# A change to a kernel

A Trainium2 kernel in raw Bass. Each change is traced through the code before it is run; then its result is given, and at the end why.

## The inputs

From the reference program:

~~~python
kernel_name = 'mk_adj_ffn_d1_adj_r2_2343b5'
~~~

The reference program's inputs, by name, type and shape:

~~~text
x: float32 [2048, 512]
adj: float32 [2048, 2048]
L0_gnn_W: float32 [8, 512, 64]
L0_gnn_a1: float32 [8, 64]
L0_gnn_a2: float32 [8, 64]
L0_gnn_W1: float32 [256, 512]
L0_gnn_b1: float32 [256]
L0_gnn_W2: float32 [128, 256]
L0_gnn_b2: float32 [128]
L0_gnn_W3: float32 [256, 128]
L0_gnn_b3: float32 [256]
L0_gnn_W4: float32 [512, 256]
L0_gnn_b4: float32 [512]
L0_ffn_gate_W: float32 [512, 8]
L0_ffn_gate_b: float32 [8]
L0_ffn_expert_W: float32 [8, 512, 512]
L0_ffn_expert_b: float32 [8, 512]
~~~

## The kernel

This version passes the check below. Parts that the changes do not touch are left out, as marked.

~~~python
from contextlib import ExitStack
import concourse.bass as bass
from concourse import mybir
ALU = mybir.AluOpType
ACT = mybir.ActivationFunctionType
AX = mybir.AxisListType
F32 = mybir.dt.float32
F32R = mybir.dt.float32r
BF16 = mybir.dt.bfloat16
RMAX = bass.bass_isa.ReduceOp.max
P = 128
N = 2048
F = 512
H = 8
D = 64
DX = D + 1
NT = N // P
KF = F // P
CH = 512
NC = N // CH
TC = CH // P
E = 8
# ... lines 23 to 31 left out
NS = (TOPK * N + E * (P - 1)) // P
XR = 3
STEEP = float(2 ** 64)
def layer_kernel(nc, x, adj_t, w, a1, a2, w1, b1, w2, b2, w3, b3, w4, b4,
                 gate_w, gate_b, expert_w, expert_b, ident, head_pick, before, route, prefix, out):
    with ExitStack() as whole:
# ... lines 38 to 68 left out
        with ExitStack() as st:
# ... lines 70 to 94 left out
            x_in = [sem(f"x_in{k}") for k in range(NC)]
# ... lines 96 to 102 left out
            wh_done, wh_out, rows_done, rows_out = sem("wh_done"), sem("wh_out"), sem("rows_done"), sem("rows_out")
# ... lines 104 to 106 left out
            with nc.Block() as block:
                @block.sync
                def _(sp):
# ... lines 110 to 116 left out
                    for k in range(1, NC):
# ... lines 118 to 124 left out
                def _(pool):
# ... lines 126 to 130 left out
                    def deviation(k):
# ... lines 132 to 136 left out
                    deviation(0)
                    pool.wait_ge(w_in, 16)
                    pool.wait_ge(a_in_s, 32)
                    for i in range(2):
                        pool.tensor_tensor(wa_prod[:, i], w_raw[:], a_in[:, i:i + 1, :].broadcast_to([P, KF, F]), ALU.mult).then_inc(wa_step, 1)
                        if i == 0:
                            deviation(1)
                    for k in range(2, NC):
                        deviation(k)
# ... lines 146 to 151 left out
                def _(dve):
# ... lines 153 to 205 left out
                    for k in range(1, NC):
                        cut_lo(k)
                        if k + 1 < NC:
                            normalise(k + 1)
                        if k + 2 < NC:
# ... lines 211 to 229 left out
                def _(act):
# ... lines 231 to 241 left out
                    def rows_copy(k):
                        here = slice(k * CH, (k + 1) * CH)
                        act.wait_ge(rows_done, k + 1)
                        act.activation(rows[:, here], p_rows[:], ACT.Copy).then_inc(rows_out, 1)
                        act.wait_ge(rows_out, k + 1)
# ... lines 247 to 259 left out
                    for k in range(NC):
# ... lines 261 to 264 left out
                        if k + 1 < NC:
                            cut_hi(k + 1)
                        if k == NC - 1:
# ... lines 268 to 275 left out
                def _(pe):
                    pe.wait_ge(id_in, 16)
                    def turn(k):
                        for u in range(TC):
                            pe.wait_ge(xn_done, k * TC + u + 1)
                            for f in range(KF):
                                mm = pe.transpose(p_x[:, f, u * P:(u + 1) * P],
                                                  xn[:, u, f * P:(f + 1) * P], id_sb[:])
                                if u == TC - 1:
                                    mm.then_inc(xt_done, 1)
                    def wh(k, tiles):
                        for u in tiles:
                            if k * TC + u >= 2:
                                pe.wait_ge(wh_out, k * TC + u - 1)
                            for f in range(KF):
# ... lines 291 to 293 left out
                                mm = pe.matmul(p_wh[:, u % 2, :], lo, w_hi[:, f, :], start=False, stop=(f == KF - 1))
                            mm.then_inc(wh_done, 1)
                    def logits(k):
                        if k:
                            pe.wait_ge(rows_out, k)
                        for n, (l, r) in enumerate([(wa_hi, xt_hi), (wa_hi, xt_lo), (wa_lo, xt_hi)]):
                            for f in range(KF):
                                mm = pe.matmul(p_rows[:], l[:, f, :], r[:, k % 2, f, :], start=(n + f == 0), stop=(n == 2 and f == KF - 1))
                        mm.then_inc(rows_done, 1)
                    turn(0)
                    pe.wait_ge(wlo_done, 1)
                    for k in range(NC):
# ... lines 306 to 309 left out
                        if k + 1 < NC:
                            turn(k + 1)
                        else:
                            pe.wait_ge(rows_out, NC)
                            for t in range(NT):
                                mm = pe.transpose(p_sd[:, t, :], rows[:, t * P:(t + 1) * P], id_sb[0:2 * H, 0:2 * H])
                            mm.then_inc(sd_done, 1)
# ... lines 317 to 321 left out
        with ExitStack() as st:
# ... lines 323 to 339 left out
            with nc.Block() as block:
# ... lines 341 to 346 left out
                def _(pe):
                    pe.wait_ge(ones_s, 1)
                    for t in range(NT):
                        mm = pe.matmul(p_cs[:], ones[:], num[:, t, :, 0:D], start=(t == 0), stop=(t == NT - 1))
                    mm.then_inc(cs_done, 1)
# ... lines 352 to 390 left out
        RB = 2
        HT = NG * TC
        with ExitStack() as st:
# ... lines 394 to 407 left out
            DXX = 2 * PARTS * DX
# ... lines 409 to 432 left out
            def heads(eng, body):
                with eng.Fori(0, NC // 2) as cc:
# ... lines 435 to 438 left out
            with nc.Block() as block:
                @block.sync
                def _(sp):
                    for c in range(1, NC):
# ... lines 443 to 446 left out
                def _(pool):
# ... lines 448 to 450 left out
                    for c in range(NC):
                        if c >= 1 and c < NC - 1:
                            pool.wait_ge(m0_ready, c * H * NG + NG)
                        for h in range(H):
                            if c < NC - 1:
# ... lines 456 to 458 left out
                            if c * H + h < NC * H - 1:
                                scale_head(pool, c * H + h, c, h, h % 2)
                @block.scalar
                def _(act):
# ... lines 463 to 479 left out
                    heads(act, body)
                    evacuate(NC * H)
                @block.vector
                def _(dve):
                    dve.sem_inc(m0_ready, NG)
                    dve.memset(fill[:], 0.0).then_inc(fill_s, 1)
                    def evacuate(n, hb):
                        dve.wait_ge(sums_used, n + 1)
                        for i in range(HALF, TC):
                            dve.wait_ge(tiles_done, n * HT + TC + i + 1)
                            dve.tensor_reduce(sums[:, 1 - hb, i], p_acc[:, i, 0:DXX].rearrange("p (m k d) -> p m d k", m=2, k=PARTS),
                                              AX.X, ALU.add).then_inc(acc_read, 1)
                    def body(n, c, h, hb, cb):
                        dve.wait_ge(conv_done, c * (NT // 2) + 1)
                        for g in range(NG):
                            edges = adj_bf[:, cb, g * JG:(g + 1) * JG, :]
                            dve.wait_ge(relu_done, (n * NG + g) * JG + (2 * NG + 1) * JG)
                            dve.tensor_tensor(m1[:, g], m1[:, g], edges, ALU.min).then_inc(m1_ready, 1)
                            dve.wait_ge(tiles_done, (n * NG + g) * TC + TC)
                            dve.wait_ge(m1_ready, n * NG + g + 1)
                            dve.tensor_tensor(m0[:, g % RB], edges, m1[:, g], ALU.subtract).then_inc(m0_ready, 1)
                            if g == 0:
                                evacuate(n, hb)
                    heads(dve, body)
                    evacuate(NC * H, 0)
                    dve.wait_ge(sums_used, NC * H + 2)
                    scale_head(dve, NC * H - 1, NC - 1, H - 1, (H - 1) % 2)
                @block.tensor
                def _(pe):
                    pe.sem_inc(m1_used, NG)
                    pe.sem_inc(tiles_done, TC)
                    pe.matmul(p_s[:, 0, :], pick[:, 0, :], s_rows3[:, 0:CH], start=True, stop=True).then_inc(s_ready, 1)
                    pe.wait_ge(fill_s, 1)
                    for i in range(TC):
                        pe.matmul(p_acc[:, i, :], fill[:], fill[:, 0:1].broadcast_to([P, CH]), start=True, stop=True).then_inc(tiles_done, 1)
                    def body(n, c, h, hb, cb):
                        for g in range(NG):
                            if g == 1:
                                pe.wait_ge(relu_done, n * NG * JG + 2 * NG * JG)
                                pe.matmul(p_s[:, 1 - hb, :], pick[:, bass.ds(h + 1, 1), :].rearrange("p a c -> p (a c)"),
                                          s_rows3[:, bass.ds(c * CH, CH)], start=True, stop=True).then_inc(s_ready, 1)
                            pe.wait_ge(m1_ready, n * NG + g + 1)
                            for i in range(TC):
                                if g == 0:
                                    if i < HALF:
                                        pe.wait_ge(acc_copied, n * HALF + i + 1)
                                    else:
                                        pe.wait_ge(acc_read, n * HALF + i - HALF + 1)
                                for j in range(JG):
                                    mm = pe.matmul(p_acc[:, i, 0:DXX // 2], m1[:, g, j, i * P:(i + 1) * P],
                                                   uv[:, g * JG + j, bass.ds(h, 1), 0].rearrange("p a k d -> p (a k d)"),
                                                   start=(g == 0 and j == 0), stop=False, skip_group_check=True)
                            mm.then_inc(m1_used, 1)
                            pe.wait_ge(m0_ready, n * NG + g + 1 + NG)
                            for i in range(TC):
                                for j in range(JG):
                                    mm = pe.matmul(p_acc[:, i, DXX // 2:DXX], m0[:, g % RB, j, i * P:(i + 1) * P],
                                                   uv[:, g * JG + j, bass.ds(h, 1), 1].rearrange("p a k d -> p (a k d)"),
                                                   start=False, stop=(g == NG - 1 and j == JG - 1), skip_group_check=True)
                                mm.then_inc(tiles_done, 1)
                    heads(pe, body)
        attention.close()
        late = ExitStack()
        x2 = sb(late, "x2", [P, NT, F])
        scores = sb(late, "scores", [P, NT, E])
        sel = sb(late, "sel", [P, NT, E])
        prefix_sb = sb(late, "prefix_sb", [P, 2, P], BF16)
        gb_sb = sb(late, "gb_sb", [P, E])
        tri = sb(late, "tri", [P, E * E])
        raw_kept = ExitStack()
        ew_raw = sb(raw_kept, "ew_raw", [P, E, KF, F])
        ew_in, small_in, xn2_out, choice_s = sem("ew_in"), sem("small_in"), sem("xn2_out"), sem("choice_s")
        with ExitStack() as st:
            layers = [("w1", w1, F, F1), ("w2", w2, F1, F2), ("w3", w3, F2, F3), ("w4", w4, F3, F), ("gate", gate_w, F, E)]
            cut = {}
            for name, src, k, m_ in layers:
                cut[name] = (sb(st, name + "_hi", [P, k // P, m_], F32R), sb(st, name + "_lo", [P, k // P, m_], F32R))
            b1_sb, b2_sb, b3_sb = sb(st, "b1_sb", [P, F1 // P]), sb(st, "b2_sb", [P, F2 // P]), sb(st, "b3_sb", [P, F3 // P])
            b4_sb = sb(st, "b4_sb", [P, F])
            h_sb = sb(st, "h_sb", [P, 2, TC, F])
            e_sb = sb(st, "e_sb", [P, TC, F])
# ... lines 561 to 567 stand in the diff
            stats = sb(st, "stats2", [P, TC, 6])
            mv = sb(st, "mv2", [P, TC, 2])
            rstd = sb(st, "rstd2", [P, TC])
            half = sb(st, "half2", [P, TC])
            eps = sb(st, "eps2", [P, TC])
            p_t = ps(st, "p_t", [P, KF, CH])
            p_m = ps(st, "p_m", [P, 4, CH])
            raw_in = [sem(f"raw_in{i}") for i in range(5)]
            b_in, raw_hi, raw_lo = sem("b_in"), sem("raw_hi"), sem("raw_lo")
            xb_in = [sem(f"xb_in{c}") for c in range(NC)]
            half_s, rden_s, h_out, min_s = sem("half_s"), sem("rden_s"), sem("h_out"), sem("min_s")
            exp_s, enc_s, gr_out, g_turned = sem("exp_s"), sem("enc_s"), sem("gr_out"), sem("g_turned")
            turned, e_hi, e_lo = sem("turned"), sem("e_hi"), sem("e_lo")
            mm_done, y_act, y_cut = sem("mm_done"), sem("y_act"), sem("y_cut")
            xb_s, x2_s, stat_s, mean_s, var_s, rstd_s = (
                sem("xb_s"), sem("x2_s"), sem("stat_s"), sem("mean_s"), sem("var_s"), sem("rstd_s"))
            xn2_s, turned2, n_hi, n_lo, g_done, g_out = (
                sem("xn2_s"), sem("turned2"), sem("n_hi"), sem("n_lo"), sem("g_done"), sem("g_out"))
            raw, at = {}, 0
            flat = x2[:].rearrange("p t f -> p (t f)")
            for name, src, k, m_ in layers:
                raw[name] = flat[:, at:at + k // P * m_].rearrange("p (k m) -> p k m", m=m_)
                at += k // P * m_
            def spare(c):
                return num[:, c * TC:(c + 1) * TC].rearrange("p t h d -> p (t h d)")[:, 0:TC * F].rearrange("p (t f) -> p t f", f=F)
            def choose(dve, tiles, gt, eq):
                count = tiles.stop - tiles.start
                mine = scores[:, tiles]
                gt, eq = (a.rearrange("p (t e f) -> p t e f", t=count, e=E) for a in (gt, eq))
                other = mine.unsqueeze(2).broadcast_to([P, count, E, E])
                own = mine.unsqueeze(3).broadcast_to([P, count, E, E])
                tri_e = tri[:].rearrange("p (e f) -> p e f", e=E).unsqueeze(1).broadcast_to([P, count, E, E])
                yield dve.tensor_tensor(mine, mine, gb_sb[:].unsqueeze(1).broadcast_to([P, count, E]), ALU.add)
                yield dve.tensor_scalar(mine, mine, GATE_EPS, None, ALU.max)
                yield dve.tensor_tensor(eq, other, own, ALU.is_equal)
                yield dve.tensor_tensor(eq, eq, tri_e, ALU.mult)
                yield dve.tensor_tensor(gt, other, own, ALU.is_gt)
                yield dve.tensor_tensor(gt, gt, eq, ALU.add)
                yield dve.tensor_reduce(sel[:, tiles], gt, AX.X, ALU.add)
                yield dve.tensor_scalar(sel[:, tiles], sel[:, tiles], float(TOPK), None, ALU.is_lt)
            def steps(stage_parts):
                for k in range(-1, NC + 2):
                    for lag, part in stage_parts:
                        if 0 <= k - lag < NC:
                            part(k - lag)
            def heads_out(eng, c):
                mine = num[:, c * TC:(c + 1) * TC]
                eng.wait_ge(rden_s, c + 1)
                if c >= 2:
                    eng.wait_ge(turned, (c - 1) * KF)
                eng.tensor_tensor(h_sb[:, c % 2].rearrange("p t (h d) -> p t h d", h=H), mine[:, :, :, 0:D],
                                  rden[:].unsqueeze(3).broadcast_to([P, TC, H, D]), ALU.mult).then_inc(h_out, 1)
            with nc.Block() as block:
                @block.sync
                def _(sp):
                    for i, (name, src, k, m_) in enumerate(layers):
                        sp.dma_start(raw[name], src.rearrange("(k p) m -> p k m", p=P)).then_inc(raw_in[i], 16)
                    for dst, src in ((b1_sb, b1), (b2_sb, b2), (b3_sb, b3)):
                        sp.dma_start(dst[:], src).then_inc(b_in, 16)
                    sp.dma_start(b4_sb[:], b4.partition_broadcast(P)).then_inc(b_in, 16)
                    for dst, src in ((gb_sb[:], gate_b.partition_broadcast(P)), (tri[:], before.partition_broadcast(P)),
                                     (prefix_sb[:].rearrange("p a c -> p (a c)"), prefix)):
                        sp.dma_start(dst, src).then_inc(small_in, 16)
                    def load(c):
                        sp.wait_ge(h_out, c + 1)
                        sp.dma_start(spare(c), x_tiles[:, c * TC:(c + 1) * TC, :]).then_inc(xb_in[c], 16)
                        for e in range(c * E // NC, (c + 1) * E // NC):
                            sp.dma_start(ew_raw[:, e], expert_w[e].rearrange("(k p) f -> p k f", p=P)).then_inc(ew_in, 16)
                    def store_norm(c):
                        sp.wait_ge(xn2_s, (c + 1) * TC)
                        sp.dma_start(xn2_d.rearrange("(t p) f -> p t f", p=P)[:, c * TC:(c + 1) * TC, :], spare(c)).then_inc(xn2_out, 16)
                    steps([(0, load), (2, store_norm)])
                @block.gpsimd
                def _(pool):
                    pool.memset(half[:], -0.5).then_inc(half_s, 1)
                    pool.memset(eps[:], LN_EPS).then_inc(half_s, 1)
                    pool.wait_ge(half_s, 2)
# ... lines 645 to 650 stand in the diff
                        pool.wait_ge(xb_in[c], 16)
                        pool.tensor_tensor(spare(c), spare(c), b4_sb[:].unsqueeze(1).broadcast_to([P, TC, F]), ALU.add).then_inc(xb_s, 1)
                    def deviation(c):
                        pool.wait_ge(mean_s, TC * (c + 1))
# ... lines 655 to 661 stand in the diff
                        if c:
                            dve.wait_ge(h_out, c)
                        dve.reciprocal(rden[:], num[:, c * TC:(c + 1) * TC, :, D]).then_inc(rden_s, 1)
# ... lines 665 to 675 stand in the diff
                        if c == 0:
                            for i, (name, src, k, m_) in enumerate(layers):
                                dve.wait_ge(raw_hi, i + 1)
                                dve.tensor_tensor(cut[name][1][:], raw[name], cut[name][0][:].bitcast(F32), ALU.subtract).then_inc(raw_lo, 1)
                    def elu(c):
                        dve.wait_ge(exp_s, 2 * c + 2)
                        dve.scalar_tensor_tensor(h_sb[:, c % 2], e_sb[:], -1.0, h_sb[:, c % 2], ALU.add, ALU.add).then_inc(enc_s, 1)
                    def enc_lo(c):
                        for f in range(KF):
                            dve.wait_ge(e_hi, c * KF + f + 1)
                            dve.tensor_tensor(et_lo[:, f, :], p_t[:, f, :], et_hi[:, f, :].bitcast(F32), ALU.subtract).then_inc(e_lo, 1)
                    def hidden_lo(c, first, slots):
                        for n, slot in enumerate(slots, first):
                            dve.wait_ge(y_act, c * 10 + 2 * n + 2)
                            dve.tensor_tensor(y_lo[:, slot, :], y_f[:, slot, :], y_hi[:, slot, :].bitcast(F32), ALU.subtract).then_inc(y_cut, 1)
                    def layer_out(c):
                        dve.wait_ge(xb_s, c + 1)
                        for i in range(TC):
                            dve.wait_ge(mm_done, c * 9 + 6 + i)
                            dve.tensor_tensor(x2[:, c * TC + i, :], p_m[:, i, :], spare(c)[:, i, :], ALU.add).then_inc(x2_s, 1)
                            dve.wait_ge(x2_s, c * TC + i + 1)
                            dve.bn_stats(stats[:, i, :], x2[:, c * TC + i, :]).then_inc(stat_s, 1)
                        for i in range(TC):
                            dve.wait_ge(stat_s, c * TC + i + 1)
                            dve.bn_aggr(mv[:, i, :], stats[:, i, :]).then_inc(mean_s, 1)
                    def norm(c):
                        dve.wait_ge(rstd_s, c + 1)
                        for i in range(TC):
                            dve.tensor_scalar(spare(c)[:, i, :], x2[:, c * TC + i, :], mv[:, i, 0:1], rstd[:, i:i + 1],
                                              ALU.subtract, ALU.mult).then_inc(xn2_s, 1)
                    def norm_lo(c):
                        for f in range(KF):
                            dve.wait_ge(n_hi, c * KF + f + 1)
                            dve.tensor_tensor(et_lo[:, f, :], p_t[:, f, :], et_hi[:, f, :].bitcast(F32), ALU.subtract).then_inc(n_lo, 1)
                    chosen = [0]
                    def early_choice(c):
                        if c == 0 or c == NC - 1:
                            return
                        if chosen[0] == 0:
                            dve.wait_ge(small_in, 48)
                            dve.wait_ge(enc_s, NC)
                        tiles = slice(0 if c == 1 else c * TC, (c + 1) * TC)
                        size = (tiles.stop - tiles.start) * E * E
                        flat = e_sb[:].rearrange("p t f -> p (t f)")
                        dve.wait_ge(g_out, c + 1)
                        for ins in choose(dve, tiles, flat[:, 0:size], flat[:, size:2 * size]):
                            ins.then_inc(choice_s, 1)
# ... lines 723 to 729 stand in the diff
                    def cut_weights(c):
                        if c == 0:
                            for i, (name, src, k, m_) in enumerate(layers):
                                act.wait_ge(raw_in[i], 16)
                                act.activation(cut[name][0][:], raw[name], ACT.Copy).then_inc(raw_hi, 1)
                            act.wait_ge(b_in, 64)
                    def exp(c):
                        act.wait_ge(min_s, c + 1)
                        act.activation(e_sb[:], e_sb[:], ACT.Exp).then_inc(exp_s, 1)
                        if c:
                            act.activation(h_sb[:, c % 2], h_sb[:, c % 2], ACT.Relu).then_inc(exp_s, 1)
                    def enc_hi(c):
                        for f in range(KF):
# ... lines 743 to 753 stand in the diff
                        for f in range(KF):
                            act.wait_ge(turned2, c * KF + f + 1)
# ... lines 756 to 768 stand in the diff
                        w_h, w_l = cut[name]
                        for n, (l, r) in enumerate([(w_h, hi), (w_l, hi), (w_h, lo)]):
                            for f in range(k):
                                mm = pe.matmul(dst, l[:, f, o * P:(o + 1) * P], r[:, f, :], start=(n + f == 0), stop=(n == 2 and f == k - 1))
                        return mm
                    def turn(src, done):
                        for f in range(KF):
                            for i in range(TC):
                                mm = pe.transpose(p_t[:, f, i * P:(i + 1) * P], src[:, i, f * P:(f + 1) * P], id_sb[:])
                            mm.then_inc(done, 1)
                    def turn_enc(c):
                        pe.wait_ge(enc_s, c + 1)
                        if c >= 2:
                            pe.wait_ge(n_lo, (c - 1) * KF)
                        turn(h_sb[:, c % 2], turned)
                    def layer1(c):
                        if c == 0:
                            pe.wait_ge(raw_lo, len(layers))
                        pe.wait_ge(e_lo, (c + 1) * KF)
                        if c:
                            pe.wait_ge(x2_s, c * TC - 2)
                        for o in range(F1 // P):
                            product(p_m[:, o, :], "w1", o, KF, et_hi, et_lo).then_inc(mm_done, 1)
                    def layer2(c):
                        pe.wait_ge(y_cut, c * 5 + 2)
                        if c:
                            pe.wait_ge(x2_s, c * TC)
                        product(p_m[:, 2, :], "w2", 0, 2, y_hi, y_lo).then_inc(mm_done, 1)
                    def layer3(c):
                        pe.wait_ge(y_cut, c * 5 + 3)
                        for o in range(F3 // P):
                            product(p_m[:, o, :], "w3", o, 1, y_hi, y_lo).then_inc(mm_done, 1)
                    def layer4(c):
                        pe.wait_ge(y_cut, c * 5 + 5)
                        if c:
                            pe.wait_ge(g_out, c)
                        w_h, w_l = cut["w4"]
# ... lines 806 to 812 stand in the diff
                        pe.wait_ge(xn2_s, (c + 1) * TC)
                        if c + 1 < NC:
                            pe.wait_ge(e_lo, (c + 2) * KF)
                        turn(spare(c), turned2)
                    def gate(c):
                        pe.wait_ge(n_lo, (c + 1) * KF)
                        w_h, w_l = cut["gate"]
                        for n, (l, r) in enumerate([(w_h, et_hi), (w_l, et_hi), (w_h, et_lo)]):
                            for f in range(KF):
                                mm = pe.matmul(p_m[0:E, 3, :], l[:, f, :], r[:, f, :], start=(n + f == 0), stop=(n == 2 and f == KF - 1))
                        mm.then_inc(g_done, 1)
                    def turn_scores(c):
                        pe.wait_ge(gr_out, c + 1)
                        for i in range(TC):
                            mm = pe.transpose(p_m[:, 3, i * E:(i + 1) * E], g_rows[:, i * P:(i + 1) * P], id_sb[0:E, 0:E])
                        mm.then_inc(g_turned, 1)
                    steps([(1, layer1), (2, turn_norm), (1, layer2), (2, gate), (1, layer3), (2, turn_scores), (0, turn_enc), (1, layer4)])
        sums_kept.close()
        raw_kept.close()
        with ExitStack() as st:
            ew_lo = sb(st, "ew_lo", [P, E, KF, F], F32R)
            ew_hi = sb(st, "ew_hi", [P, E, KF, F], F32R)
            xt_hi = sb(st, "xt_hi2", [P, XR, F], F32R)
            xt_lo = sb(st, "xt_lo2", [P, XR, F], F32R)
            ring = sb(st, "ring", [P, 2 * XR, F])
            eb_bc = sb(st, "eb_bc", [P, E, F])
            route_sb = sb(st, "route_sb", [P, P + NS + 1 + NT + 1])
            iota_bf = sb(st, "iota_bf", [P, P], BF16)
            tile_t_bf = sb(st, "tile_t_bf", [P, NT], BF16)
            rest_bf = sb(st, "rest_bf", [P, 2 * NT], BF16)
            sel_bf = sb(st, "sel_bf", [P, NT + 1, E], BF16)
            pr = sb(st, "pr", [P, NT, E])
            col = sb(st, "col", [P, 4, NT])
            ahead = sb(st, "ahead", [P, NT + 1, E])
            pos_e = sb(st, "pos_e", [P, NT, E])
            base = sb(st, "base", [P, 2, E])
            pos = sb(st, "pos", [P, 2, NT])
            tile_no = sb(st, "tile_no", [P, 2 * NT])
            wts = sb(st, "wts", [P, 2, NT])
            pos_u = sb(st, "pos_u", [P, 2, NT], mybir.dt.uint32)
            ids = sb(st, "ids", [P, NS], mybir.dt.uint32)
            slot_e = sb(st, "slot_e", [P, NS], mybir.dt.int32)
            p_t = ps(st, "p_t2", [P, XR, F])
            p_y = ps(st, "p_y", [P, XR, F])
            p_r = ps(st, "p_r", [P, F])
            xg, y_ring = ring[:, 0:XR, :], ring[:, XR:2 * XR, :]
            work = ring[:].rearrange("p r f -> p (r f)")
            gt, eq = work[:, 0:TC * E * E], work[:, TC * E * E:2 * TC * E * E]
            ge = work[:, 0:NT * (NS + 1)].bitcast(BF16).rearrange("p (t s) -> p t s", t=2 * NT)
            cmp = work[:, 2 * NT * (NS + 1):][:, 0:NS * E]
            cmp_n = cmp[:, 0:E * NT].rearrange("p (e k) -> p e k", e=E)
            cmp_e = cmp[:, 0:E * E].rearrange("p (e f) -> p e f", e=E)
            cmp_s = cmp.rearrange("p (s e) -> p s e", e=E)
            QW = 2 * NT * NS
            one_q = work[:, 2 * XR * F - QW:].bitcast(BF16).rearrange("p (t a s) -> p t a s", t=2 * NT, a=2)
            one_r = eb_bc[:, E // 2:, :].rearrange("p e f -> p (e f)").bitcast(BF16).rearrange("p (t r) -> p t r", t=2 * NT)
            own_q = eb_bc[:, 0:E // 2, :].rearrange("p e f -> p (e f)")[:, 0:QW // 2].bitcast(BF16).rearrange("p (t s) -> p t s", t=2 * NT)
            back = eb_bc
            iota_r = route_sb[:, 0:P]
            bound = route_sb[:, P:P + NS + 1]
            tile_t = route_sb[:, P + NS + 1:P + NS + 1 + NT]
            own_p = route_sb[:, P + NS + 1 + NT:P + NS + 2 + NT]
            eb_in, sc_step, ex2_s, ewhi_s, ewlo_s = sem("eb_in"), sem("sc_step"), sem("ex2_s"), sem("ewhi_s"), sem("ewlo_s")
            prefix_done, node_done, q_scaled, ids_done = sem("prefix_done"), sem("node_done"), sem("q_scaled"), sem("ids_done")
            xg_in = [sem(f"xg_in{r}") for r in range(XR)]
            turned3, xthi_s, xtlo_s, y_done, y_s = sem("turned3"), sem("xthi_s"), sem("xtlo_s"), sem("y_done"), sem("y_s")
            y_out = [sem(f"y_out{r}") for r in range(XR)]
            GB = E
            route_in = sem("route_in")
            back_in = [sem(f"back_in{i}") for i in range(GB)]
            mixed, out_s = sem("mixed"), sem("out_s")
            AT_SEL, AT_PR, AT_Q, AT_R = 9, 11, 26, 30
            DVE_CUTS = (2, 5, 7)
            def slot_tiles(eng, body):
                with eng.Fori(0, NS // XR - 1) as k:
                    for r in range(XR):
                        body(k * XR + r, k, r, False)
                for r in range(XR):
                    body(NS - XR + r, NS // XR - 1, r, r == XR - 1)
            with nc.Block() as block:
                @block.sync
                def _(sp):
                    sp.wait_ge(xn2_out, 16 * NC)
# ... lines 896 to 909 left out
                def _(pool):
# ... lines 911 to 914 left out
                    pool.wait_ge(xn2_out, 16 * NC)
# ... lines 916 to 947 left out
                def _(dve):
                    steps = [0]
                    def step(ins):
                        steps[0] += 1
                        ins.then_inc(sc_step, 1)
                        dve.wait_ge(sc_step, steps[0])
# ... lines 954 to 960 left out
                    dve.wait_ge(xn2_out, 16 * NC)
# ... lines 962 to 968 left out
                    assert steps[0] == AT_SEL
                    step(dve.tensor_reduce(col[:, 0, :], scores[:], AX.X, ALU.max))
                    step(dve.tensor_tensor(pr[:], scores[:], col[:, 0, :].unsqueeze(2).broadcast_to([P, NT, E]), ALU.subtract))
                    assert steps[0] == AT_PR
# ... lines 973 to 992 left out
                    assert steps[0] == AT_Q
# ... lines 994 to 1000 left out
                    assert steps[0] == AT_R
# ... lines 1002 to 1050 left out
                def _(pe):
# ... lines 1052 to 1055 left out
                    for t in range(NT):
                        mm = pe.matmul(counts[:, t + 1:, :], prefix_sb[:, 1, :], sel_bf[:, t:t + 1, :].broadcast_to([P, NT - t, E]),
                                       start=False, stop=(t == NT - 1), skip_group_check=True)
                    mm.then_inc(prefix_done, 1)
                    pe.wait_ge(q_scaled, 1)
                    for i in range(2 * NT):
                        if i % NT == 0:
                            pe.wait_ge(sc_step, AT_R - 1 + i // NT)
                        mm = pe.matmul(p_r[:, 256:256 + 2 * NS], one_r[:, i, :], one_q[:, i].rearrange("p a s -> p (a s)"),
                                       start=(i == 0), stop=(i == 2 * NT - 1))
                    mm.then_inc(node_done, 1)
                    def turn(k, r):
                        pe.wait_ge(xg_in[r], k * 16 + 16)
                        for f in range(KF):
                            mm = pe.transpose(p_t[:, r, f * P:(f + 1) * P], xg[:, r, f * P:(f + 1) * P], id_sb[:])
                        mm.then_inc(turned3, 1)
                    def body(s, k, r, last):
# ... lines 1073 to 1077 left out
                        for f in range(KF):
# ... lines 1079 to 1082 left out
                            mm = pe.matmul(p_y[:, r, :], lo, w_h, start=False, stop=(f == KF - 1))
                        mm.then_inc(y_done, 1)
# ... lines 1085 to 1129 left out
~~~

## The check

Each version is built for the chip and then run in the instruction-level simulator with its race detector on. The run must end, and the outputs must be finite and agree with the reference within bounds. A version can fail by a data race, a semaphore race, a deadlock, NaN or inf, wrong values, a read of memory that it has not written, or a refusal by the build. The simulator fills memory that was never written with NaN and refuses most reads of bytes that still belong to an earlier tile.

## Change 1, to the kernel above

~~~diff
--- before.py
+++ after.py
@@ -561,7 +561,7 @@
             et_hi = sb(st, "et_hi", [P, KF, CH], F32R)
             et_lo = sb(st, "et_lo", [P, KF, CH], F32R)
             y_f = sb(st, "y_f", [P, 2, CH])
-            g_rows = y_f[0:E, 1, :]
+            g_rows = y_f[0:E, 0, :]
             y_hi = sb(st, "y_hi", [P, 2, CH], F32R)
             y_lo = sb(st, "y_lo", [P, 2, CH], F32R)
             rden = sb(st, "rden", [P, TC, H])
@@ -645,6 +645,11 @@
                     def heads(c):
                         if c:
                             heads_out(pool, c)
+                    def negative(c):
+                        if c:
+                            pool.wait_ge(h_out, c + 1)
+                            pool.wait_ge(enc_s, c)
+                            pool.tensor_scalar(e_sb[:], h_sb[:, c % 2], 0.0, None, ALU.min).then_inc(min_s, 1)
                     def residual(c):
                         if c == 0:
                             pool.wait_ge(b_in, 64)
@@ -655,7 +660,7 @@
                         pool.tensor_tensor(rstd[:], mv[:, :, 1], eps[:], ALU.add).then_inc(var_s, 1)
                         pool.wait_ge(var_s, c + 1)
                         pool.tensor_tensor(rstd[:], rstd[:], half[:], ALU.pow).then_inc(rstd_s, 1)
-                    steps([(-1, heads), (0, residual), (1, deviation)])
+                    steps([(-1, heads), (0, residual), (-1, negative), (1, deviation)])
                 @block.vector
                 def _(dve):
                     def inverse(c):
@@ -665,11 +670,9 @@
                         if c == 0:
                             heads_out(dve, c)
                     def negative(c):
-                        dve.wait_ge(h_out, c + 1)
-                        if c:
-                            dve.wait_ge(enc_s, c)
-                        dve.tensor_scalar(e_sb[:], h_sb[:, c % 2], 0.0, None, ALU.min).then_inc(min_s, 1)
                         if c == 0:
+                            dve.wait_ge(h_out, 1)
+                            dve.tensor_scalar(e_sb[:], h_sb[:, 0], 0.0, None, ALU.min).then_inc(min_s, 1)
                             dve.wait_ge(min_s, 1)
                             dve.tensor_scalar(h_sb[:, c % 2], h_sb[:, c % 2], 0.0, None, ALU.max).then_inc(exp_s, 1)
                     def cut_weights(c):
@@ -723,7 +726,7 @@
                             chosen[0] += 1
                             dve.wait_ge(choice_s, chosen[0])
                     steps([(2, norm), (3, early_choice), (-1, inverse), (1, lambda c: hidden_lo(c, 0, (0, 1))), (2, norm_lo),
-                           (1, lambda c: hidden_lo(c, 2, (0,))), (0, elu), (0, cut_weights), (1, lambda c: hidden_lo(c, 3, (0, 1))),
+                           (1, lambda c: hidden_lo(c, 2, (0,))), (0, elu), (0, cut_weights), (1, lambda c: hidden_lo(c, 3, (1, 0))),
                            (0, enc_lo), (-1, negative), (1, layer_out)])
                 @block.scalar
                 def _(act):
@@ -743,11 +746,11 @@
                             act.wait_ge(turned, c * KF + f + 1)
                             act.activation(et_hi[:, f, :], p_t[:, f, :], ACT.Copy).then_inc(e_hi, 1)
                     hidden = [(0, b1_sb[:, 0:1], 0), (1, b1_sb[:, 1:2], 1), (2, b2_sb[:, 0:1], 0),
-                              (0, b3_sb[:, 0:1], 0), (1, b3_sb[:, 1:2], 1)]
+                              (0, b3_sb[:, 0:1], 1), (1, b3_sb[:, 1:2], 0)]
                     def relu(c, which):
                         for n in which:
                             bank, bias, slot = hidden[n]
-                            act.wait_ge(mm_done, c * 9 + (5 if n == 3 else n + 1))
+                            act.wait_ge(mm_done, c * 9 + n + 1)
                             act.activation(y_f[:, slot, :], p_m[:, bank, :], ACT.Relu, bias=bias).then_inc(y_act, 1)
                             act.activation(y_hi[:, slot, :], p_m[:, bank, :], ACT.Relu, bias=bias).then_inc(y_act, 1)
                     def norm_hi(c):
@@ -756,13 +759,14 @@
                             act.activation(et_hi[:, f, :], p_t[:, f, :], ACT.Copy).then_inc(n_hi, 1)
                     def rows_out(c):
                         act.wait_ge(g_done, c + 1)
+                        act.wait_ge(y_cut, (c + 1) * 5 + 3 if c + 1 < NC else NC * 5)
                         act.activation(g_rows, p_m[0:E, 3, :], ACT.Copy).then_inc(gr_out, 1)
                     def scores_out(c):
                         act.wait_ge(g_turned, c + 1)
                         act.activation(scores[:, c * TC:(c + 1) * TC, :], p_m[:, 3, 0:TC * E].rearrange("p (t e) -> p t e", e=E),
                                        ACT.Copy).then_inc(g_out, 1)
                     steps([(0, cut_weights), (1, lambda c: relu(c, (0, 1))), (2, norm_hi), (1, lambda c: relu(c, (2,))),
-                           (2, rows_out), (2, scores_out), (1, lambda c: relu(c, (3, 4))), (0, enc_hi), (-1, exp)])
+                           (2, rows_out), (1, lambda c: relu(c, (3,))), (2, scores_out), (1, lambda c: relu(c, (4,))), (0, enc_hi), (-1, exp)])
                 @block.tensor
                 def _(pe):
                     def product(dst, name, o, k, hi, lo):
@@ -806,7 +810,7 @@
                         for i in range(TC):
                             for n, (l, r) in enumerate([(y_hi, w_h), (y_hi, w_l), (y_lo, w_h)]):
                                 for f in range(2):
-                                    mm = pe.matmul(p_m[:, i, :], l[:, f, i * P:(i + 1) * P], r[:, f, :],
+                                    mm = pe.matmul(p_m[:, i, :], l[:, 1 - f, i * P:(i + 1) * P], r[:, f, :],
                                                    start=(n + f == 0), stop=(n == 2 and f == 1))
                             mm.then_inc(mm_done, 1)
                     def turn_norm(c):
~~~

### Trace

**Step 1. The hunks, in order.**
1. `g_rows` moves from `y_f[0:E, 1, :]` to `y_f[0:E, 0, :]` (SBUF).
2. Pool gains `negative(c)` for c = 1..3. It reads `h_sb[:, c % 2]`, writes `e_sb`, waits on `h_out` and `enc_s`, and increments `min_s`.
3. Pool's `steps` list places it at lag -1, between `residual` and `deviation`.
4. DVE's `negative` does work only for c = 0. Its waits on `h_out` and `enc_s` for c ≥ 1 go.
5. DVE's `hidden_lo(c, 3, ...)` takes slots (1, 0) instead of (0, 1).
6. Act's `hidden[3]` goes to slot 1 and `hidden[4]` to slot 0. The `mm_done` wait of n = 3 drops from 5 to 4.
7. Act's `rows_out` gains a `y_cut` wait. `scores_out` now stands between relu 3 and relu 4.
8. PE's `layer4` reads its stationary operand at `1 - f`.

**Step 2. Values through the hidden slots.** Layer 3 writes o = 0 to bank 0 and o = 1 to bank 1. Entry n = 3 takes bank 0 with `b3_sb[:, 0:1]` into slot 1, and n = 4 takes bank 1 with `b3_sb[:, 1:2]` into slot 0. `hidden_lo` at n = 3 uses slot 1 and waits for `y_act` c*10+8. At n = 4 it uses slot 0 and waits for c*10+10. Both match, since each relu adds two. In `layer4`, f = 0 pairs slot 1 (part 0) with `r[:, 0, :]`, and f = 1 pairs slot 0 (part 1) with `r[:, 1, :]`. `y_hi` and `y_lo` both go through the same `l[:, 1 - f, ...]`, so the sum is the old one with consistent names.

**Step 3. Does relu 3 overwrite something still being read?** For c = 0, `mm_done` counts 1, 2 (layer 1), 3 (layer 2), 4, 5 (layer 3) and 6..9 (layer 4). Relu 3 starts at 4, while the o = 1 product may be running. That product has k = 1, so `r[:, f, :]` names slot 0 only, and it writes bank 1. Relu 3 reads bank 0 and writes slot 1 of `y_f` and `y_hi`. Slot 1 was last read by layer 2, covered by `mm_done` 3; the Trainium skill's TensorE page says matmuls start and complete in program order. `y_f` slot 1 was read by `hidden_lo` n = 1, and layer 2 waited for `y_cut` 2. There is no bank clash, and the lower count suffices.

Relu 4 writes slot 0, which layer 3 does read, and it waits for `c * 9 + n + 1` = 5. The writes to `y_lo` follow `y_act` and inherit the same order. For c = 3 the counts are 31 and 32, with the same relation. Relu(c+1, 0) waits for layer 1 of c+1, which follows `layer4(c)` and its wait for `y_cut` c*5+5.

**Step 4. Can `g_rows` in slot 0 collide with chunk c+1?** At k = 2, Act's order is relu(1, 0/1), `norm_hi(0)`, relu(1, 2), `rows_out(0)`, relu(1, 3), `scores_out(0)`, relu(1, 4). Relu(1, 2) fills `y_f` slot 0 and DVE's `hidden_lo(1, 2)` reads it. `rows_out(0)` waits for `y_cut` 1*5+3 = 8, exactly that reader. Relu(1, 3) touches slot 1. Relu(1, 4) overwrites slot 0 only after `scores_out(0)` has waited for `g_turned` 1, the end of PE's reads of `g_rows`. At k = 4, c = 2, the wait is 18. At k = 5, c = 3, it is `NC*5` = 20, all cuts done, and no relu of another chunk follows. Every neighbour in that slot has a wait of its own.

**Step 5. Do the new Act waits close a cycle?** `rows_out(0)` needs `g_done` 1 and `y_cut` 8. DVE reaches `hidden_lo(1, 2)` after `norm_lo(0)`, which needs `norm_hi(0)`, earlier on Act. PE reaches `gate(0)` after `layer2(1)`, which needs `y_cut` 7 from relu(1, 0/1), also earlier. `scores_out(0)` needs `turn_scores(0)`, which stands after `layer3(1)`; that asks for `y_cut` 8, not for relu 3 or 4. `layer4(1)` needs `y_cut` 10, but it stands after `turn_scores`. `turn_enc(2)` lies between them and needs `enc_s` 3. `elu(2)` needs `exp(2)`, issued by Act in the trip before. The chain is forward only.

**Step 6. Bank 3.** For c < 3, `layer2(c+1)` waits for x2_s (c+1)*4, so `layer_out(c)` has left bank 3 before `gate(c)`; for c = 3, `turn_norm(3)` waits for `xn2_s` 16, which follows `layer_out(3)` on DVE. `rows_out` reads after `g_done`, `turn_scores` writes after `gr_out`, `scores_out` reads after `g_turned`, and `layer4(c+1)` waits for `g_out` c+1. Moving `scores_out` earlier breaks none of these.

**Step 7. Pool's `negative`: data.** For c = 1 at k = 0, `heads_out(pool, 1)` writes `h_sb[:, 1]` and raises `h_out` to 2. `negative(1)` waits for 2, giving the completion wait that the GPSIMD page asks for where cores could differ. Its write of `e_sb` must follow `elu(0)`'s read, and `pool.wait_ge(enc_s, 1)` says so; `elu(0)` itself followed `exp(0)`. `exp(1)` waits for `min_s` 2 and only then changes `e_sb` and applies Relu in place to `h_sb[:, 1]`, so Pool's read is over. For c = 3 the counts are 4, 3 and 4.

`heads_out(3)` reuses `h_sb[:, 1]` after `turned` 8, hence after `elu(1)` and everything before it. Both operands are SBUF, fp32, with no PSUM, so GpSimd's access rule holds. Later, `early_choice(1)` uses `e_sb` as scratch, but it waits for `enc_s` 4, which lies behind Pool's last write.

**Step 8. Are increments of `min_s` from two engines ambiguous?** DVE gives the first. Pool's first follows `enc_s` 1, which follows `exp_s` 2, for which `exp(0)` waited on `min_s` 1 and DVE's own Relu waited on the same count. Pool cannot satisfy the wait for 1. The remaining increments are Pool's alone.

**Step 9. Pool's order and the removed DVE waits.** At k = 1, Pool runs `heads(2)`, `residual(1)`, `negative(2)`, `deviation(0)`. `negative(2)` needs `elu(1)`, which needs `exp(1)`, fed by `negative(1)` a trip earlier. DVE reaches `elu(1)` through `inverse(2)` and `hidden_lo(0, ...)`, none of which needs `deviation(0)`. `norm(0)` at k = 2 needs `deviation(0)`, and nothing ahead of that waits on `norm(0)`. At k = 2, `heads(3)` needs `inverse(3)`, after `norm(0)`, while `negative(3)` needs `elu(2)`, behind it. `residual(3)` needs `load(3)`, after `store_norm(0)`, which needs `norm(0)`. This also clears.

The removed DVE waits guarded only the moved read and write. `inverse(c)` keeps `dve.wait_ge(h_out, c)` for `rden`, and `negative(0)` keeps its wait for 1.

**Step 10. Weighing.** No step left a fault open. The riskiest new access is the write of `g_rows` into `y_f` slot 0 between two uses by chunk c+1. It is closed by the new `act.wait_ge(y_cut, ...)` before it and by `act.wait_ge(g_turned, c + 1)` ahead of relu 4. The forecast is that the version passes; residual doubt is a hidden builder rule for Pool's `tensor_scalar`.

Verdict before the run: it passes the check (chance of passing: 93 in 100).

### Result

The version passed the check.

## Why change 1 passed

A near version failed with a data race:

~~~text
RaceCondition: Single-core race (core 0)
WRITE(y_f) without proper synchronization with prior op READ(y_f) which is DVE instruction #539, but this WRITE is only synchronized with DVE instructions through #538.
Prior Instruction I-4468 : DVE TensorTensor wait:S[y_act]>=16 out=[dt.float32r@y_lo_set:[[1024, 128], [1, 512]]] in=[dt.float32@y_f_set:[[1024, 128], [1, 512]], dt.float32@y_hi_set:[[1024, 128], [1, 512]]] op=AluOpType.subtract  update:S[y_cut]++1
Current Instruction I-4733 : ACT Activation wait:S[g_done]>=1 out=[dt.float32@y_f_set:[[1024, 8], [1, 512]]] in=[dt.float32@p_m_set+1536:[[2048, 8], [1, 512]], 0, 1, 0] func=ActivationFunctionType.Copy  update:S[gr_out]++1
~~~

From that version to this one:

~~~diff
--- before.py
+++ after.py
@@ -760,4 +760,5 @@
                     def rows_out(c):
                         act.wait_ge(g_done, c + 1)
+                        act.wait_ge(y_cut, (c + 1) * 5 + 3 if c + 1 < NC else NC * 5)
                         act.activation(g_rows, p_m[0:E, 3, :], ACT.Copy).then_inc(gr_out, 1)
                     def scores_out(c):
~~~

The place most likely to break is `g_rows = y_f[0:E, 0, :]`. In trip k = 2, Act's relu(1, (2,)) fills `y_f` slot 0, and DVE's `hidden_lo(1, 2, (0,))` reads it after `y_act` 1*10+2*2+2 = 16. Next on Act, `rows_out(0)` writes the same slot.

Its `g_done` wait does not cover that read: PE issues `gate(0)` after `layer2(1)`, whose wait is `y_cut` 7, and before `layer3(1)`, which asks for 8. The added `act.wait_ge(y_cut, (c + 1) * 5 + 3 ...)` asks for 1*5+3 = 8, the increment of exactly that subtract.

The near version differs by this line alone. Its message names the DVE TensorTensor with `wait:S[y_act]>=16` as the unordered read and the Act Copy with `wait:S[g_done]>=1` as the write, synchronized only through #538.

The slot's later reuse is held too: relu(1, 3) goes to slot 1, and relu(1, 4) comes after `act.wait_ge(g_turned, c + 1)`. With the old slot 1, the last DVE reader was cut n = 1, already behind `layer2`'s `y_cut` wait of c*5+2.

The deciding rule, that a write must be synchronized past the earlier read (here by a wait on a count which includes it), comes from the message; the counts come from the code.

The trace in hindsight. The forecast was right. Step 4 decided it: it recounted the reader at `y_cut` 8 and tied the new wait to "exactly that reader", the pair that the near version's message names. Step 5 showed that the added wait closes no cycle. One remark in step 6 is false: it speaks of "Moving `scores_out` earlier", but in Act's list the diff moves `scores_out` later, from before relu 3 to after it. The orderings which that step lists rest on semaphore waits and still hold, so the verdict stands. The pass settles for the build and simulator the doubt in step 10 about Pool's `tensor_scalar`; a run on a chip is not run. No verdict rested on left-out lines.

To carry over. When a scratch alias moves to another slot of a shared buffer, list the readers of that slot that other engines issue nearby, and check that the alias's write waits, for each of those engines, on a count that includes the last of its readers; of other engines' work, a matmul's completion covers only what PE had waited for before it.
